# Reordering the TensorE work in the peeled first trip of attention pass 0, pair 0: late f1 projections against the attention tiles

A Trainium2 kernel in raw Bass, reviewed for correctness before it was run.

## The reference

~~~python
import numpy as np
import jax
import jax.numpy as jnp
def _softmax(x, axis=-1):
    return jax.nn.softmax(x, axis=axis)
def _gelu(x):
    return jax.nn.gelu(x, approximate=True)
def _silu(x):
    return jax.nn.silu(x)
def _sigmoid(x):
    return jax.nn.sigmoid(x)
def _layernorm(x, axis=-1, eps=1e-05):
    m = jnp.mean(x, axis=axis, keepdims=True)
    v = jnp.var(x, axis=axis, keepdims=True)
    return (x - m) / jnp.sqrt(v + eps)
def _scatter_add(tgt, idx, src, axis=0):
    return tgt.at[idx].add(src)
def _segment_sum(src, seg, n):
    return jax.ops.segment_sum(src, seg, n)
kernel_name = 'mk_adj_resnorm_d4_adj_r2_817e0f'
def setup_inputs(seed: int=0):
    np.random.seed(seed)
    _w = jnp.asarray
    def _rec_inputs():
        import jax
        import jax.numpy as jnp
        _gk = jax.random.key(seed)
        x = -0.001003 + 1 * jax.random.normal(jax.random.fold_in(_gk, 1), (2048, 256), jnp.float32)
        _w = (1.0 + jnp.arange(2048, dtype=jnp.float32)) ** (-0.5)
        _w = _w / _w.mean()
        _pij = jnp.clip(0.0078125 * _w[:, None] * _w[None, :], 0.0, 1.0)
        _a = jax.random.uniform(jax.random.fold_in(_gk, 2), (2048, 2048)) < _pij
        _a = jnp.logical_or(_a, jnp.eye(2048, dtype=bool))
        _af = _a.astype(jnp.float32)
        adj = _af
        return (x, adj)
    x, adj = _rec_inputs()
    def _L0_gnn_setup():
        import jax, jax.numpy as jnp
        import numpy as np
        N, F, H = (1536, 256, 4)
        D = F // H
        ALPHA = 0.5
        EPS = 1e-06
        def _batchnorm(x, gamma, beta):
            m = jnp.mean(x, axis=0)
            v = jnp.var(x, axis=0)
            return (x - m) * jax.lax.rsqrt(v + EPS) * gamma + beta
        def _masked_softmax(scores, mask):
            s = jnp.where(mask, scores, -jnp.inf)
            att = jax.nn.softmax(s, axis=-1)
            return jnp.where(mask, att, 0.0)
        def _mlp_block(x, Wm, bm, g, b):
            h = jax.nn.elu(x @ Wm.T + bm) + x
            return _batchnorm(h, g, b)
        key = jax.random.key(seed)
        ks = jax.random.split(key, 12)
        X = jax.random.normal(ks[0], (N, F), dtype=jnp.float32)
        eye = jnp.eye(N, dtype=jnp.float32)
        local = (jax.random.uniform(ks[1], (N, N)) < 32.0 / N).astype(jnp.float32)
        local = jnp.clip(local + eye, 0.0, 1.0)
        longr = (jax.random.uniform(ks[2], (N, N)) < 16.0 / N).astype(jnp.float32)
        longr = jnp.clip(longr + eye, 0.0, 1.0)
        W = jax.random.normal(ks[3], (H, D, D), dtype=jnp.float32) * 0.1
        V = jax.random.normal(ks[4], (H, 2, D, 1), dtype=jnp.float32) * 0.1
        return {'X': X, 'local_pattern': local, 'long_range_pattern': longr, 'W': W, 'V': V, 'enc_bn_gamma': jnp.ones((F,), jnp.float32), 'enc_bn_beta': jnp.zeros((F,), jnp.float32), 'enc_mlp_W': jax.random.normal(ks[5], (F, F), dtype=jnp.float32) * 0.02, 'enc_mlp_b': jnp.zeros((F,), jnp.float32), 'enc_mlp_bn_gamma': jnp.ones((F,), jnp.float32), 'enc_mlp_bn_beta': jnp.zeros((F,), jnp.float32), 'dec_mlp_W': jax.random.normal(ks[6], (F, F), dtype=jnp.float32) * 0.02, 'dec_mlp_b': jnp.zeros((F,), jnp.float32), 'dec_mlp_bn_gamma': jnp.ones((F,), jnp.float32), 'dec_mlp_bn_beta': jnp.zeros((F,), jnp.float32)}
    _L0_gnn_all = _L0_gnn_setup()
    _L0_gnn_in = {k: v for k, v in _L0_gnn_all.items() if k in ('W', 'V', 'enc_bn_gamma', 'enc_bn_beta', 'enc_mlp_W', 'enc_mlp_b', 'enc_mlp_bn_gamma', 'enc_mlp_bn_beta', 'dec_mlp_W', 'dec_mlp_b', 'dec_mlp_bn_gamma', 'dec_mlp_bn_beta')}
    del _L0_gnn_all
    def _L1_gnn_setup():
        import jax, jax.numpy as jnp
        import numpy as np
        N = 4096
        DIN = 256
        DOUT = 256
        key = jax.random.key(seed)
        k1, k2, k3 = jax.random.split(key, 3)
        H_in = jax.random.normal(k1, (N, DIN), dtype=jnp.float32)
        u = jax.random.uniform(k2, (N, N), dtype=jnp.float32)
        upper = (u < 0.005).astype(jnp.float32)
        upper = jnp.triu(upper, k=1)
        A = upper + upper.T
        limit = np.sqrt(6.0 / (DIN + DOUT)).astype(np.float32)
        W = jax.random.uniform(k3, (DIN, DOUT), dtype=jnp.float32, minval=-limit, maxval=limit)
        return {'H_in': H_in, 'A': A, 'W': W}
    _L1_gnn_all = _L1_gnn_setup()
    _L1_gnn_in = {k: v for k, v in _L1_gnn_all.items() if k in ('W',)}
    del _L1_gnn_all
    def _L2_gnn_setup():
        import jax, jax.numpy as jnp
        import numpy as np
        N = 4096
        DIM_IN = 256
        DIM_Q = 256
        DIM_K = 256
        key = jax.random.key(seed)
        ks = jax.random.split(key, 9)
        s = 0.02
        return {'x': jax.random.normal(ks[0], (N, DIM_IN), dtype=jnp.float32), 'adj_matrix': jax.random.normal(ks[1], (N, N), dtype=jnp.float32), 'spatial_matrix': jax.random.normal(ks[2], (N, N), dtype=jnp.float32), 'Wq': jax.random.normal(ks[3], (DIM_IN, DIM_Q), dtype=jnp.float32) * s, 'bq': jax.random.normal(ks[4], (DIM_Q,), dtype=jnp.float32) * s, 'Wk': jax.random.normal(ks[5], (DIM_IN, DIM_K), dtype=jnp.float32) * s, 'bk': jax.random.normal(ks[6], (DIM_K,), dtype=jnp.float32) * s, 'Wv': jax.random.normal(ks[7], (DIM_IN, DIM_K), dtype=jnp.float32) * s, 'bv': jax.random.normal(ks[8], (DIM_K,), dtype=jnp.float32) * s}
    _L2_gnn_all = _L2_gnn_setup()
    _L2_gnn_in = {k: v for k, v in _L2_gnn_all.items() if k in ('Wq', 'bq', 'Wk', 'bk', 'Wv', 'bv')}
    del _L2_gnn_all
    def _L3_gnn_setup():
        import jax, jax.numpy as jnp
        import numpy as np
        EPS = 1e-08
        key = jax.random.key(seed)
        k1, k2, k3, k4 = jax.random.split(key, 4)
        N, IN, OUT = (4096, 256, 256)
        x = jax.random.normal(k1, (N, IN), dtype=jnp.float32)
        adj = jax.random.uniform(k2, (N, N), dtype=jnp.float32)
        W = jax.random.normal(k3, (OUT, IN), dtype=jnp.float32) * (1.0 / np.sqrt(IN))
        b = jax.random.normal(k4, (OUT,), dtype=jnp.float32) * 0.01
        return {'x': x, 'adj': adj, 'W': W, 'b': b}
    _L3_gnn_all = _L3_gnn_setup()
    _L3_gnn_in = {k: v for k, v in _L3_gnn_all.items() if k in ('W', 'b')}
    del _L3_gnn_all
    return {'x': x, 'adj': adj, 'L0_gnn_W': _L0_gnn_in['W'], 'L0_gnn_V': _L0_gnn_in['V'], 'L0_gnn_enc_bn_gamma': _L0_gnn_in['enc_bn_gamma'], 'L0_gnn_enc_bn_beta': _L0_gnn_in['enc_bn_beta'], 'L0_gnn_enc_mlp_W': _L0_gnn_in['enc_mlp_W'], 'L0_gnn_enc_mlp_b': _L0_gnn_in['enc_mlp_b'], 'L0_gnn_enc_mlp_bn_gamma': _L0_gnn_in['enc_mlp_bn_gamma'], 'L0_gnn_enc_mlp_bn_beta': _L0_gnn_in['enc_mlp_bn_beta'], 'L0_gnn_dec_mlp_W': _L0_gnn_in['dec_mlp_W'], 'L0_gnn_dec_mlp_b': _L0_gnn_in['dec_mlp_b'], 'L0_gnn_dec_mlp_bn_gamma': _L0_gnn_in['dec_mlp_bn_gamma'], 'L0_gnn_dec_mlp_bn_beta': _L0_gnn_in['dec_mlp_bn_beta'], 'L1_gnn_W': _L1_gnn_in['W'], 'L2_gnn_Wq': _L2_gnn_in['Wq'], 'L2_gnn_bq': _L2_gnn_in['bq'], 'L2_gnn_Wk': _L2_gnn_in['Wk'], 'L2_gnn_bk': _L2_gnn_in['bk'], 'L2_gnn_Wv': _L2_gnn_in['Wv'], 'L2_gnn_bv': _L2_gnn_in['bv'], 'L3_gnn_W': _L3_gnn_in['W'], 'L3_gnn_b': _L3_gnn_in['b']}
def reference(x, adj, L0_gnn_W, L0_gnn_V, L0_gnn_enc_bn_gamma, L0_gnn_enc_bn_beta, L0_gnn_enc_mlp_W, L0_gnn_enc_mlp_b, L0_gnn_enc_mlp_bn_gamma, L0_gnn_enc_mlp_bn_beta, L0_gnn_dec_mlp_W, L0_gnn_dec_mlp_b, L0_gnn_dec_mlp_bn_gamma, L0_gnn_dec_mlp_bn_beta, L1_gnn_W, L2_gnn_Wq, L2_gnn_bq, L2_gnn_Wk, L2_gnn_bk, L2_gnn_Wv, L2_gnn_bv, L3_gnn_W, L3_gnn_b):
    import jax
    import jax.numpy as jnp
    def _L0_gnn_ref(X, local_pattern, long_range_pattern, W, V, enc_bn_gamma, enc_bn_beta, enc_mlp_W, enc_mlp_b, enc_mlp_bn_gamma, enc_mlp_bn_beta, dec_mlp_W, dec_mlp_b, dec_mlp_bn_gamma, dec_mlp_bn_beta):
        import jax, jax.numpy as jnp
        import numpy as np
        N, F, H = (1536, 256, 4)
        D = F // H
        ALPHA = 0.5
        EPS = 1e-06
        def _batchnorm(x, gamma, beta):
            m = jnp.mean(x, axis=0)
            v = jnp.var(x, axis=0)
            return (x - m) * jax.lax.rsqrt(v + EPS) * gamma + beta
        def _masked_softmax(scores, mask):
            s = jnp.where(mask, scores, -jnp.inf)
            att = jax.nn.softmax(s, axis=-1)
            return jnp.where(mask, att, 0.0)
        def _mlp_block(x, Wm, bm, g, b):
            h = jax.nn.elu(x @ Wm.T + bm) + x
            return _batchnorm(h, g, b)
        n = X.shape[0]
        Xh = X.reshape(n, H, D).transpose(1, 0, 2)
        Xw = jnp.einsum('hnd,hde->hne', Xh, W)
        f1 = jnp.einsum('hnd,hd->hn', Xw, V[:, 0, :, 0])
        f2 = jnp.einsum('hnd,hd->hn', Xw, V[:, 1, :, 0])
        sig = jax.nn.sigmoid(f1[:, :, None] + f2[:, None, :])
        lmask = (local_pattern != 0)[None]
        gmask = (long_range_pattern != 0)[None]
        local_att = _masked_softmax(local_pattern[None] * sig, lmask)
        long_att = _masked_softmax(long_range_pattern[None] * sig, gmask)
        att = ALPHA * long_att + (1.0 - ALPHA) * local_att
        Xa = jnp.einsum('hij,hjd->hid', att, Xw)
        Xc = Xa.transpose(1, 0, 2).reshape(n, F)
        Xn = _batchnorm(Xc, enc_bn_gamma, enc_bn_beta)
        emb = _mlp_block(Xn, enc_mlp_W, enc_mlp_b, enc_mlp_bn_gamma, enc_mlp_bn_beta)
        Yh = emb.reshape(n, H, D).transpose(1, 0, 2)
        Y = jnp.einsum('hij,hjd->hid', att, Yh)
        Y = jnp.einsum('hnd,hed->hne', Y, W)
        Yc = Y.transpose(1, 0, 2).reshape(n, F)
        Yc = jax.nn.elu(Yc)
        out = _mlp_block(Yc, dec_mlp_W, dec_mlp_b, dec_mlp_bn_gamma, dec_mlp_bn_beta)
        return out
    def _L1_gnn_ref(H_in, A, W):
        import jax, jax.numpy as jnp
        import numpy as np
        N = 4096
        DIN = 256
        DOUT = 256
        A_ = A + jnp.eye(A.shape[0], dtype=A.dtype)
        d_inv_sqrt = jax.lax.rsqrt(A_.sum(axis=1))
        A_norm = A_ * d_inv_sqrt[:, None] * d_inv_sqrt[None, :]
        H_out = jnp.matmul(jnp.matmul(A_norm, H_in), W)
        return jax.nn.relu(H_out)
    def _L2_gnn_ref(x, adj_matrix, spatial_matrix, Wq, bq, Wk, bk, Wv, bv):
        import jax, jax.numpy as jnp
        import numpy as np
        N = 4096
        DIM_IN = 256
        DIM_Q = 256
        DIM_K = 256
        query = x @ Wq + bq
        key = x @ Wk + bk
        value = x @ Wv + bv
        scale = 1.0 / jnp.sqrt(jnp.asarray(query.shape[-1], dtype=query.dtype))
        a = query @ key.T * scale
        a = a + adj_matrix + spatial_matrix
        attn = jax.nn.softmax(a, axis=-1)
        return attn @ value
    def _L3_gnn_ref(x, adj, W, b):
        import jax, jax.numpy as jnp
        import numpy as np
        EPS = 1e-08
        deg = adj.sum(axis=1)
        dis = (deg + EPS) ** (-0.5)
        a_norm = dis[:, None] * adj * dis[None, :]
        h = a_norm @ x
        return h @ W.T + b
    x = _layernorm(x + _L0_gnn_ref(x, adj, adj, L0_gnn_W, L0_gnn_V, L0_gnn_enc_bn_gamma, L0_gnn_enc_bn_beta, L0_gnn_enc_mlp_W, L0_gnn_enc_mlp_b, L0_gnn_enc_mlp_bn_gamma, L0_gnn_enc_mlp_bn_beta, L0_gnn_dec_mlp_W, L0_gnn_dec_mlp_b, L0_gnn_dec_mlp_bn_gamma, L0_gnn_dec_mlp_bn_beta), axis=-1)
    x = _layernorm(x + _L1_gnn_ref(x, adj, L1_gnn_W), axis=-1)
    x = _layernorm(x + _L2_gnn_ref(x, adj, adj, L2_gnn_Wq, L2_gnn_bq, L2_gnn_Wk, L2_gnn_bk, L2_gnn_Wv, L2_gnn_bv), axis=-1)
    x = _layernorm(x + _L3_gnn_ref(x, adj, L3_gnn_W, L3_gnn_b), axis=-1)
    return x
_drawn_inputs = setup_inputs
def setup_inputs(seed=0):
    import zlib
    import numpy as np
    out = dict(_drawn_inputs(seed))
    spreads = {'L0_gnn_enc_bn_gamma': (1.0, 0.2),
     'L0_gnn_enc_bn_beta': (0.0, 2.0),
     'L0_gnn_enc_mlp_b': (0.0, 0.8),
     'L0_gnn_enc_mlp_bn_gamma': (1.0, 0.2),
     'L0_gnn_enc_mlp_bn_beta': (0.0, 0.423),
     'L0_gnn_dec_mlp_b': (0.0, 0.706),
     'L0_gnn_dec_mlp_bn_gamma': (1.0, 0.2),
     'L0_gnn_dec_mlp_bn_beta': (0.0, 0.1)}
    factors = {'L2_gnn_Wq': 8.0, 'L2_gnn_bq': 8.0, 'L2_gnn_Wk': 8.0, 'L2_gnn_bk': 64.0, 'L3_gnn_b': 6.589}
    for name, (base, spread) in spreads.items():
        noise = np.random.default_rng([zlib.crc32(name.encode()), seed]).standard_normal(out[name].shape)
        drawn = base * np.exp(spread * noise) if base else spread * noise
        out[name] = jnp.asarray(drawn.astype(out[name].dtype))
    for name, factor in factors.items():
        out[name] = (out[name] * factor).astype(out[name].dtype)
    return out
~~~

## The kernel before

This version passed the check below.

Parts that the change does not touch are left out, as marked.

~~~python
from contextlib import ExitStack
import concourse.bass as bass
from concourse import mybir
ACT = mybir.ActivationFunctionType
ALU = mybir.AluOpType
AX = mybir.AxisListType
F32 = mybir.dt.float32
BF16 = mybir.dt.bfloat16
P = 128
N = 2048
F = 256
H = 4
D = F // H
NB = N // P
FB = F // P
CH = 512
NC = N // CH
BPC = CH // P
EPS_BN = 1e-6
EPS_LN = 1e-5
EPS_DEG = 1e-8
MOVING = 96
GB = BPC
NG = NB // GB
TINY = 1e-30
PER_BANK = 6
HEAD_BANKS = 3
W_ENC, W_DEC, W_L1, W_Q, W_K, W_V, W_L3 = range(7)
G_ENC, B_ENC, BIAS_ENC, G_ENC2, B_ENC2, BIAS_DEC, G_DEC, B_DEC, BIAS_Q, BIAS_K = range(10)
def gnn_stack(nc, x, xT, adjT, wbd, wtbd, v0rep, v1, weights, params, rows, out):
    with ExitStack() as ctx:
        def sb(name, shape, dt=F32):
            return ctx.enter_context(nc.sbuf_tensor(name, shape, dt))
        def sem(name):
            return ctx.enter_context(nc.semaphore(name))
# ... lines 36 to 104 left out
        ps = ctx.enter_context(nc.psum_tensor("ps", [P, 8, CH], F32))
# ... lines 106 to 158 left out
        PAIR = 2 * NB
        PASS = 2 * PAIR
# ... lines 161 to 179 left out
        def _(pool):
# ... lines 181 to 194 left out
            def moving(ps_no, pair):
                g0 = PASS * ps_no + PAIR * pair
                with pool.Fori(0, NB // 2) as m:
                    for k in range(4):
                        if g0 == 0:
                            pool.wait_ge(kept["xw"], 2 * m + (k // 2 + 1))
                        h = 2 * pair + k % 2
                        pool.wait_ge(att_free, 4 * m + (g0 + k + 1))
                        pool.tensor_copy(mov_s[:, k:k + 1, 0:D], yh[:, bass.ds(2 * m + k // 2, 1), h * D:(h + 1) * D])\
                            .then_inc(mov_ready, 1)
# ... lines 205 to 230 left out
            def q_copies(g):
                for t in range(GB):
                    if isinstance(g, int) and g * GB + t + 2 >= NB:
                        continue
                    pool.wait_ge(s_full, GB * g + (t + 1))
# ... lines 236 to 244 left out
        def _(act):
# ... lines 246 to 258 left out
            def attention(ps_no, pair, between=None):
                g0 = PASS * ps_no + PAIR * pair
                def two_tiles(m, k):
                    for t in (k, k + 1):
                        if g0 == 0 and isinstance(m, int) and k == 0:
                            if t:
                                keep_f1(1)
                            act.wait_ge(kept["f1"], NC * (t + 1))
                        h = 2 * pair + t % 2
                        act.wait_ge(att_free, 4 * m + (g0 + t + 1))
                        if g0 == 0:
                            act.wait_ge(f2_kept, 2 * m + (k // 2 + 1))
                        act.activation(att[:, t:t + 1, :], f1[:, h:h + 1, :], ACT.Tanh, scale=0.5,
                                       bias=f2_half[:, bass.ds(2 * m + k // 2, 1), h]).then_inc(tanh_done, 1)
                    act.wait_ge(tanh_done, 4 * m + (g0 + k + 2))
                    act.activation(att[:, k:k + 2, :], att[:, k:k + 2, :], ACT.Exp, scale=0.5).then_inc(exp_done, 2)
                peel = g0 == 0 or between is not None
                if peel:
                    two_tiles(0, 0)
                    if between is not None:
                        between()
                    two_tiles(0, 2)
# ... lines 281 to 294 left out
            def elu_parts(st, bias):
                nonlocal elu_n
                for k in range(8):
                    b = par[:, bias, k % FB:k % FB + 1] if bias is not None else 0.0
                    act.wait_ge(full[st], k + 1)
                    if elu_n >= 2:
# ... lines 301 to 358 left out
        def _(v):
# ... lines 360 to 379 left out
            def mask_tile(ps_no, pair, m, k):
                g0 = PASS * ps_no + PAIR * pair
                row = adj_t[:, bass.ds(2 * m + k // 2, 1), :]
                if g0 == 0 and k % 2 == 0:
                    v.wait_ge(adj_in[k // 2], 16 * m + 16)
                    v.tensor_copy(row, adj_row[:, k // 2:k // 2 + 1, :]).then_inc(adj_cast, 1)
                    v.wait_ge(adj_cast, 2 * m + (k // 2 + 1))
                v.wait_ge(exp_done, 4 * m + (g0 + k + 1))
                for o in (0, N // 2):
                    v.tensor_tensor(att[:, k:k + 1, o:o + N // 2], att[:, k:k + 1, o:o + N // 2],
                                    row[:, :, o:o + N // 2], ALU.mult).then_inc(mask_done, 1)
            def mask(ps_no, pair, first=0):
                first_way = ps_no == 0 and pair == 0
                for k in range(first, 4 if first or first_way else 0):
                    mask_tile(ps_no, pair, 0, k)
# ... lines 395 to 444 left out
            def elu_join(st, dst, residual, measure=False, heads_first=False):
                nonlocal elu_n
                for k in range(8):
# ... lines 448 to 454 left out
                    v.wait_ge(elu_free, elu_n)
                    if residual is not None:
                        ins = v.scalar_tensor_tensor(cols, cols, -1.0, residual[:, c, i * CH:(i + 1) * CH], ALU.add, ALU.add)
                    else:
                        ins = v.tensor_scalar(cols, cols, -1.0, None, ALU.add)
                    ins.then_inc(elu_done, 1)
                    if measure and k:
                        v.wait_ge(elu_done, elu_n - 1)
                        bn_measure(dst, k - 1)
# ... lines 464 to 514 left out
                v.tensor_scalar(ln_ve[:, slot, :], ln_mv[:, slot, :, 1], EPS_LN, None, ALU.add).then_inc(ln_var, 1)
            def ln_apply(ln, g, slot):
                v.wait_ge(ln_rstd, g + (NG * ln + 1))
                for t in range(GB):
                    row = x_now[:, bass.ds(GB * g + t, 1), :]
                    ins = v.tensor_scalar(row, row, ln_mv[:, slot, t, 0:1], ln_rs[:, slot, t:t + 1],
                                          ALU.subtract, ALU.mult)
                ins.then_inc(ln_done, 1)
            def cut_scale(cut, ln, g, rem):
                v.wait_ge(ln_done, g + (NG * ln + 1))
                v.tensor_tensor(rem, x_now[:, bass.ds(GB * g, GB), :],
                                dinv[:, cut, bass.ds(g, 1), :].rearrange("p a b -> p (a b)").unsqueeze(2).broadcast_to([P, GB, F]),
                                ALU.mult).then_inc(cut_rest[0], 1)
            def cut_less(cut, g, s, rem):
                v.wait_ge(part_ready[s - 1], g + (NG * cut + 1))
                v.tensor_tensor(rem, rem, parts[cut][s - 1][:, bass.ds(GB * g, GB), :], ALU.subtract).then_inc(cut_rest[s], 1)
            for t in range(NG + 4):
                if t < NG:
                    v.wait_ge(full["l0"], 2 * t + 2)
                    for b in range(GB):
                        o = (b % 2) * F
                        ins = v.bn_stats(ln_st[:, t % 2, b, :], ps[:, 2 * t + b // 2, o:o + F])
                    ins.then_inc(ln_stats, 1)
                    ln_measure(0, t, t % 2)
                if 0 <= t - 1 < NG:
                    cut_scale(0, 0, t - 1, rest[0][:, (t - 1) * GB:t * GB, :])
                if t < NG:
                    v.wait_ge(ln_rstd, t + 1)
                    v.scalar_tensor_tensor(ln_shift[:, t % 2, :], ln_mv[:, t % 2, :, 0], -1.0, ln_rs[:, t % 2, :],
                                           ALU.mult, ALU.mult).then_inc(ln_shift_ready, 1)
                for s in (1, 2):
                    g = t - 1 - s
                    if 0 <= g < NG:
                        cut_less(0, g, s, rest[0][:, g * GB:(g + 1) * GB, :])
            def gcn_tail(layer, ln):
                with v.Fori(0, NG) as g:
                    for t in range(GB):
                        z = ps[:, 2 + t // 2:3 + t // 2, (t % 2) * F:(t % 2) * F + F]
                        row = nodes[:, bass.ds(GB * g + t, 1), :]
                        d = dinv[:, layer, bass.ds(g, 1), t]
                        if t % 2 == 0:
                            v.wait_ge(full["z"], 2 * g + (8 * layer + t // 2 + 3))
                        if layer:
                            ins = v.scalar_tensor_tensor(row, z, d, row_s[:, 1:2, :], ALU.mult, ALU.add)
                        else:
                            ins = v.tensor_scalar(row, z, d, 0.0, ALU.mult, ALU.max)
                        if t % 2:
                            ins.then_inc(kept["z"], 1)
                    v.wait_ge(kept["z"], 2 * g + (8 * layer + 2 + 2))
                    rows_g = x_now[:, bass.ds(GB * g, GB), :]
                    v.tensor_tensor(rows_g, rows_g, nodes[:, bass.ds(GB * g, GB), :], ALU.add).then_inc(z_added, 1)
                    wait_apart(z_added, g + (NG * layer + 1))
                    for t in range(GB):
                        ins = v.bn_stats(ln_st[:, 0:1, t, :], x_now[:, bass.ds(GB * g + t, 1), :])
                    ins.then_inc(ln_stats, 1)
                    ln_measure(ln, g, 0)
                    ln_apply(ln, g, 0)
            gcn_tail(0, 1)
            self_loops(ALU.subtract)
            for k in range(16):
                i, c = divmod(k % 8, FB)
                dst = (feat_2 if k < 8 else feat_3)[:, c, i * CH:(i + 1) * CH]
                bank = chunk_bank(i) + c
                v.wait_ge(full["qk"], k + 1)
                if k < 8:
                    ins = v.tensor_scalar(dst, ps[:, bank, :], par[:, BIAS_Q, c:c + 1], 1.0 / 16, ALU.add, ALU.mult)
                else:
                    ins = v.tensor_scalar(dst, ps[:, bank, :], par[:, BIAS_K, c:c + 1], None, ALU.add)
                ins.then_inc(kept["qk"], 1)
            def keep_values(k):
                v.wait_ge(full["v"], k + 1)
                v.tensor_tensor(nodes[:, 2 * k:2 * k + 2, :], ps[:, 4 + k % 4, :].rearrange("p (b f) -> p b f", b=2),
                                row_s[:, 0:1, :].broadcast_to([P, 2, F]), ALU.add).then_inc(kept["v"], 1)
            def row_max(ib, b):
                v.wait_ge(s_full, ib + 1)
                v.tensor_reduce(neg_max[:, b:b + 1], ps[:, 0:4, :], AX.XY, ALU.max, negate=True).then_inc(max_ready, 1)
            def tail(ib, b):
                for q, bank in ((1, 5), (3, 4)):
                    v.wait_ge(t_full, 4 * ib + (q + 1))
                    v.tensor_copy(prob_t[:, b, q * BPC:(q + 1) * BPC, :],
                                  ps[:, bank, :].rearrange("p (k i) -> p k i", k=BPC)).then_inc(t_dve, 1)
            def finish(ib, t):
                v.wait_ge(p_ready, ib + 1)
                v.reciprocal(row_inv[:, bass.ds(ib, 1)], row_sum[:, bass.ds(ib, 1)]).then_inc(inv_ready, 1)
                v.wait_ge(o_full, ib + 1)
                v.wait_ge(inv_ready, ib + 1)
                v.scalar_tensor_tensor(x_now[:, bass.ds(ib, 1), :], ps[:, 7:8, 0:F], row_inv[:, bass.ds(ib, 1)],
                                       x_now[:, bass.ds(ib, 1), :], ALU.mult, ALU.add).then_inc(o_kept, 1)
                wait_apart(o_kept, ib + 1)
                ins = v.bn_stats(ln_st[:, 0:1, t, :], x_now[:, bass.ds(ib, 1), :])
                if t == GB - 1:
                    ins.then_inc(ln_stats, 1)
            def attend_group(g):
                for t in range(GB):
                    tail(GB * g + t, t % 2)
                    if not (isinstance(g, int) and t == GB - 1):
                        row_max(GB * g + (t + 1), (t + 1) % 2)
                    finish(GB * g + t, t)
                ln_measure(2, g, 0)
                ln_apply(2, g, 0)
                cut_scale(1, 2, g, rest[1])
                for s in range(3):
                    if s:
                        cut_less(1, g, s, rest[1])
                    v.wait_ge(cut_rest[s], g + (NG + 1))
                    v.tensor_copy(parts[1][s][:, bass.ds(GB * g, GB), :], rest[1]).then_inc(part_ready[s], 1)
            for k in range(4):
                keep_values(k)
            row_max(0, 0)
            for k in range(4, 8):
                keep_values(k)
            with v.Fori(0, NG - 1) as g:
                attend_group(g)
            attend_group(NG - 1)
            gcn_tail(1, 3)
        @block.tensor
        def _(pe):
            def feature_product(st, w, src, first=lambda k: None):
                for i in range(NC):
                    for e in range(FB):
                        k = i * FB + e
                        first(k)
                        for f in range(FB):
                            mm = pe.matmul(ps[:, k, :], w_all[:, w, f, e * P:(e + 1) * P],
                                           src[:, f, i * CH:(i + 1) * CH], start=f == 0, stop=f == FB - 1)
                        mm.then_inc(full[st], 1)
            def heads_to_features(st, ps_no):
                for c in range(FB):
                    for i in range(NC):
                        k = c * NC + i
                        pe.wait_ge(acc_kept, 4 * ps_no + (3 if k < HEAD_BANKS else 4))
                        if ps_no and k >= 6:
                            pe.wait_ge(kept["deg"], 2)
                        for t in range(BPC):
                            mm = pe.transpose(ps[:, k, t * P:(t + 1) * P],
                                              nodes[:, i * BPC + t, c * P:(c + 1) * P], ident[:])
                        mm.then_inc(full[st], 1)
            def to_nodes(st, src, first=lambda k: None):
                for k in range(8):
                    first(k)
                    for b in (2 * k, 2 * k + 1):
                        for c in range(FB):
                            mm = pe.transpose(ps[:, k, (b % 2) * F + c * P:(b % 2) * F + (c + 1) * P],
                                              src[:, c, b * P:(b + 1) * P], ident[:])
                    mm.then_inc(full[st], 1)
            pe.wait_ge(in_h, 64)
            for h in range(H):
                mm = pe.matmul(ps[:, 7, h * P:(h + 1) * P], wtbd_s[:, h // 2, :], v0_s[:, h, :], start=True, stop=True)
            mm.then_inc(full["wv"], 1)
            for c in range(FB):
                mm = pe.matmul(ps[:, 6, 2 * c:2 * c + 2], wtbd_s[:, c, :], v1_s[:, c, :], start=True, stop=True)
            mm.then_inc(full["wv"], 1)
            pe.wait_ge(in_x, 32)
            def f1_chunk(h, i, bank):
                pe.matmul(ps[:, bank, :], wv0_s[:, h, :], x_t[:, h // 2, i * CH:(i + 1) * CH],
                          start=True, stop=True).then_inc(full["f1"], 1)
            def xw_block(b):
                if b > 4:
                    pe.wait_ge(kept["xw"], b - 3)
                elif b:
                    pe.wait_ge(kept["f1"], b % 4 + 1)
                for c in range(FB):
                    mm = pe.matmul(ps[:, xw_bank(b), c * (P + 2):(c + 1) * (P + 2)], x_t[:, c, b * P:(b + 1) * P],
                                   wbd_x[:, c, :], start=True, stop=True)
                mm.then_inc(full["xw"], 1)
            pe.wait_ge(kept["wv"], 2)
            xw_block(0)
            for i in range(NC):
                f1_chunk(0, i, i)
            pe.wait_ge(kept["xw"], 1)
            for i in range(NC):
                f1_chunk(1, i, 4 + i)
            for b in range(1, NB):
                xw_block(b)
            def attend(ps_no, pair):
                wid = D + 1
                g0 = PASS * ps_no + PAIR * pair
                def open_banks(banks):
                    for b in banks:
                        pe.matmul(ps[:, b, :], zeros_b[:, 0:P], zeros_b[:], start=True, stop=True, skip_group_check=True)
                def tile(m, k):
                    pe.wait_ge(mov_ready, 4 * m + (g0 + k + 1))
                    for b in range(NB):
                        if b % (NB // 2) == 0:
                            pe.wait_ge(mask_done, 8 * m + (2 * (g0 + k) + b // (NB // 2) + 1))
                        o = (b % PER_BANK) * wid
                        mm = pe.matmul(ps[:, HEAD_BANKS * (k % 2) + b // PER_BANK, o:o + MOVING],
                                       att[:, k, b * P:(b + 1) * P], mov_s[:, k, :],
                                       start=False, stop=True, skip_group_check=True)
                    mm.then_inc(att_free, 1)
                def degrees(m):
                    for u in range(2):
                        for t in range(2):
                            mm = pe.matmul(ps[:, 6 + t, :], ones_b[:],
                                           adj_t[:, bass.ds(2 * m + u, 1), (2 * pair + t) * CH:(2 * pair + t + 1) * CH],
                                           start=False, stop=True, skip_group_check=True)
                    mm.then_inc(full["deg"], 1)
                for k in range(4):
                    if not g0 and k == 0:
                        pe.wait_ge(kept["xw"], NB)
                    if not g0 and k == 1:
                        pe.wait_ge(kept["f1"], 2 * NC)
                    if k < 2:
                        if g0:
                            pe.wait_ge(acc_kept, 2 * (2 * ps_no + pair - 1) + k + 1)
                        open_banks(range(HEAD_BANKS * k, HEAD_BANKS * (k + 1)))
                    tile(0, k)
                    if not g0:
                        for n in (2 * k, 2 * k + 1):
                            if k:
                                pe.wait_ge(f1_late, n - 1)
                            f1_chunk(2 + n // NC, n % NC, 6 + n % 2)
                if ps_no:
                    if pair:
                        pe.wait_ge(kept["deg"], 1)
                    open_banks((6, 7))
                    degrees(0)
                with pe.Fori(1, NB // 2) as m:
                    for k in range(4):
                        tile(m, k)
                    if ps_no:
                        degrees(m)
            pe.wait_ge(consts, 6)
            attend(0, 0)
            attend(0, 1)
            heads_to_features("xcT", 0)
            pe.wait_ge(in_w, 64)
            pe.wait_ge(kept["xcT"], 8)
            feature_product("enc", W_ENC, feat_1, first=lambda k: pe.wait_ge(bn_done, 2 * (k // 4) + 2))
            def emb_ready(k):
                pe.wait_ge(bn_done, 4 + 2 * (k // 4) + 2)
                pe.wait_ge(kept["enc"], k + 1)
            to_nodes("emb", feat_2, first=emb_ready)
            pe.wait_ge(kept["emb"], 8)
            attend(1, 0)
            attend(1, 1)
            heads_to_features("yT", 1)
            for c in range(FB):
                for i in range(NC):
                    pe.wait_ge(kept["yT"], c * NC + i + 1)
                    pe.matmul(ps[:, c * NC + i, :], wtbd_s[:, c, :], feat_1[:, c, i * CH:(i + 1) * CH],
                              start=True, stop=True).then_inc(full["yw"], 1)
            def dec_ready(k):
                pe.wait_ge(kept["yw"], k + 1)
                pe.wait_ge(elu_done, 8 + NC + k // FB + 1)
            feature_product("dec", W_DEC, feat_2, first=dec_ready)
            for k in range(8):
                pe.wait_ge(kept["dec"], k + 1)
                pe.matmul(ps[:, k, :], ident[:], x_now[:, 2 * k:2 * k + 2, :], start=True, stop=False,
                          skip_group_check=True)
            for k in range(8):
                pe.wait_ge(bn_done, 8 + 2 * (k // 4) + 2)
                for b in (2 * k, 2 * k + 1):
                    for c in range(FB):
                        o = (b % 2) * F + c * P
                        mm = pe.matmul(ps[:, k, o:o + P], feat_1[:, c, b * P:(b + 1) * P], ident[:],
                                       start=False, stop=True, skip_group_check=True)
                mm.then_inc(full["l0"], 1)
            def gcn(layer, w):
                def ax_part(m, c, s, j):
                    return pe.matmul(ps[:, c, :], parts[layer][s][:, j, c * P:(c + 1) * P],
                                     adj_t[:, j, bass.ds(m * CH, CH)], start=s == 0 and j == 0,
                                     stop=j == NB - 1 and s == 2, skip_group_check=True)
                def ax(m, c):
                    pe.wait_ge(kept["ax"], FB * m + (8 * layer + c + 1))
                    for s in range(3):
                        for j in range(NB):
                            mm = ax_part(m, c, s, j)
                    mm.then_inc(full["ax"], 1)
                def z(m):
                    pe.wait_ge(kept["ax"], FB * m + (8 * layer + 2 + 2))
                    for k in range(2):
                        pe.wait_ge(kept["z"], 2 * m + (8 * layer + k + 1))
                        for b in (2 * k, 2 * k + 1):
                            for f in range(FB):
                                mm = pe.matmul(ps[:, 2 + k, (b % 2) * F:(b % 2) * F + F], ax_chunk[:, f, b * P:(b + 1) * P],
                                               w_all[:, w, f, :], start=f == 0, stop=f == FB - 1)
                        mm.then_inc(full["z"], 1)
                pe.wait_ge(kept["ax"], 8 * layer + 2)
                for g in range(NG):
                    for s in range(3):
                        pe.wait_ge(part_ready[s], NG * layer + g + 1)
                        for c in range(FB):
                            for j in range(g * GB, (g + 1) * GB):
                                mm = ax_part(0, c, s, j)
                            if g == NG - 1 and s == 2:
                                mm.then_inc(full["ax"], 1)
                with pe.Fori(0, NC - 1) as m:
                    ax(m + 1, 0)
                    z(m)
                    ax(m + 1, 1)
                z(NC - 1)
            pe.wait_ge(ln_done, 1)
            pe.wait_ge(loops_set, 2)
            gcn(0, W_L1)
            def x2_chunk(i):
                pe.wait_ge(ln_done, NG + i + 1)
                for c in range(FB):
                    for t in range(BPC):
                        mm = pe.transpose(ps[:, chunk_bank(i) + c, t * P:(t + 1) * P],
                                          x_now[:, i * BPC + t, c * P:(c + 1) * P], ident[:])
                    mm.then_inc(full["x2T"], 1)
            def qk_chunk(w, i, first):
                for e in range(FB):
                    first(i * FB + e)
                    for f in range(FB):
                        mm = pe.matmul(ps[:, chunk_bank(i) + e, :], w_all[:, w, f, e * P:(e + 1) * P],
                                       feat_1[:, f, i * CH:(i + 1) * CH], start=f == 0, stop=f == FB - 1)
                    mm.then_inc(full["qk"], 1)
            def value_blocks(ks):
                for k in ks:
                    if k < 4:
                        pe.wait_ge(kept["qk"], 8 + k + 1)
                    else:
                        pe.wait_ge(kept["v"], k - 3)
                    for b in (2 * k, 2 * k + 1):
                        for f in range(FB):
                            mm = pe.matmul(ps[:, 4 + k % 4, (b % 2) * F:(b % 2) * F + F], feat_1[:, f, b * P:(b + 1) * P],
                                           w_all[:, W_V, f, :], start=f == 0, stop=f == FB - 1)
                    mm.then_inc(full["v"], 1)
            for i in range(NC - 1):
                x2_chunk(i)
            for i in range(NC - 1):
                qk_chunk(W_Q, i, lambda k: pe.wait_ge(kept["x2T"], FB * (k // FB + 1)))
            x2_chunk(NC - 1)
            qk_chunk(W_Q, NC - 1, lambda k: pe.wait_ge(kept["x2T"], 8))
            for i in range(NC):
                qk_chunk(W_K, i, lambda k: pe.wait_ge(kept["qk"], k + 1))
            def scores(ib, b, free):
                pe.wait_ge(q_ready, ib + 1)
                if free:
                    pe.wait_ge(p_ready, ib)
                for jc in range(NC):
                    for f in range(FB):
                        pe.matmul(ps[:, jc, :], q_blk[:, b, f, :], feat_3[:, f, jc * CH:(jc + 1) * CH],
                                  start=f == 0, stop=False, skip_group_check=True)
                    for t in range(BPC):
                        mm = pe.matmul(ps[:, jc, t * P:(t + 1) * P], adj_t[:, jc * BPC + t, bass.ds(ib * P, P)],
                                       two_b[:], start=False, stop=True, skip_group_check=True)
                mm.then_inc(s_full, 1)
            def values(ib, b, first=False):
                pe.wait_ge(p_ready, ib + 1)
                for q, bank in enumerate((4, 5, 6, 4)):
                    if q == 3:
                        pe.wait_ge(t_act, 2 * ib + 1)
                    elif not first:
                        if q == 1:
                            pe.wait_ge(t_dve, 2 * ib - 1)
                        elif q == 0:
                            pe.wait_ge(t_dve, 2 * ib)
                        else:
                            pe.wait_ge(t_act, 2 * ib)
                    for t in range(BPC):
                        j = q * BPC + t
                        mm = pe.transpose(ps[:, bank, t * P:(t + 1) * P], prob[:, b, j * P:(j + 1) * P], ident[:])
                    mm.then_inc(t_full, 1)
                if not first:
                    pe.wait_ge(o_kept, ib)
                for q in range(NC):
                    pe.wait_ge(t_act if q % 2 == 0 else t_dve, 2 * ib + (q // 2 + 1))
                    for t in range(BPC):
                        j = q * BPC + t
                        mm = pe.matmul(ps[:, 7, 0:F], prob_t[:, b, j, :], nodes[:, j, :],
                                       start=j == 0, stop=j == NB - 1)
                mm.then_inc(o_full, 1)
            value_blocks(range(4))
            pe.wait_ge(kept["qk"], 16)
            pe.wait_ge(loops_set, 4)
            scores(0, 0, False)
            value_blocks(range(4, 8))
            scores(1, 1, True)
            pe.wait_ge(kept["v"], 8)
            values(0, 0, first=True)
            with pe.Fori(0, NB // 2 - 1) as m:
                scores(2 * m + 2, 0, True)
                values(2 * m + 1, 1)
                scores(2 * m + 3, 1, True)
                values(2 * m + 2, 0)
            values(NB - 1, 1)
            pe.wait_ge(o_kept, NB)
            gcn(1, W_L3)
def kernel(x, adj, L0_gnn_W, L0_gnn_V, L0_gnn_enc_bn_gamma, L0_gnn_enc_bn_beta, L0_gnn_enc_mlp_W,
           L0_gnn_enc_mlp_b, L0_gnn_enc_mlp_bn_gamma, L0_gnn_enc_mlp_bn_beta, L0_gnn_dec_mlp_W,
           L0_gnn_dec_mlp_b, L0_gnn_dec_mlp_bn_gamma, L0_gnn_dec_mlp_bn_beta, L1_gnn_W,
           L2_gnn_Wq, L2_gnn_bq, L2_gnn_Wk, L2_gnn_bk, L2_gnn_Wv, L2_gnn_bv, L3_gnn_W, L3_gnn_b):
    import numpy as np
    import concourse.bacc as bacc
    from concourse.bass_utils import run_bass_kernel_spmd
    W, V = np.asarray(L0_gnn_W), np.asarray(L0_gnn_V)
    wbd = np.zeros((FB, P, P), W.dtype)
    wtbd = np.zeros((FB, P, P), W.dtype)
    v0rep = np.zeros((H, P, P), V.dtype)
    v1 = np.zeros((FB, P, 2), V.dtype)
    for h in range(H):
        c, r = divmod(h, 2)
        rows = slice(r * D, (r + 1) * D)
        wbd[c, rows, rows] = W[h]
        wtbd[c, rows, rows] = W[h].T
        v0rep[h, rows, :] = V[h, 0]
        v1[c, rows, r] = V[h, 1, :, 0]
    def blocks(w):
        return np.asarray(w).reshape(FB, P, F).transpose(1, 0, 2)
    weights = np.stack([blocks(np.asarray(L0_gnn_enc_mlp_W).T), blocks(np.asarray(L0_gnn_dec_mlp_W).T),
                        blocks(L1_gnn_W), blocks(L2_gnn_Wq), blocks(L2_gnn_Wk), blocks(L2_gnn_Wv),
                        blocks(np.asarray(L3_gnn_W).T)], axis=1)
    params = np.stack([np.asarray(a).reshape(FB, P).T for a in (
        L0_gnn_enc_bn_gamma, L0_gnn_enc_bn_beta, L0_gnn_enc_mlp_b, L0_gnn_enc_mlp_bn_gamma,
        L0_gnn_enc_mlp_bn_beta, L0_gnn_dec_mlp_b, L0_gnn_dec_mlp_bn_gamma, L0_gnn_dec_mlp_bn_beta,
        L2_gnn_bq, L2_gnn_bk)], axis=1)
    rows = np.stack([np.broadcast_to(np.asarray(a), (P, F)) for a in (L2_gnn_bv, L3_gnn_b)], axis=1)
    x, adj = np.asarray(x), np.asarray(adj)
    arrays = {k: np.ascontiguousarray(a) for k, a in dict(
        x=x, xT=x.T, adjT=adj.T, wbd=wbd, wtbd=wtbd, v0rep=v0rep, v1=v1, weights=weights,
        params=params, rows=rows).items()}
    nc = bacc.Bacc("TRN2", target_bir_lowering=False, num_devices=1)
    aps = {k: nc.dram_tensor("in_" + k, a.shape, mybir.dt.from_np(a.dtype), kind="ExternalInput").ap()
           for k, a in arrays.items()}
    out = nc.dram_tensor("out", (N, F), F32, kind="ExternalOutput").ap()
# ... lines 933 to 936 left out
~~~

## The change

In the first trip of the first attention pass, TensorE also computes the f1 projections of heads 2 and 3, two 512-column chunks per tile, into banks 6 and 7. The change issues each pair of chunks before the attention tile instead of after it, so TensorE has work while the tanh, exp and mask of that tile are still running. The wait that frees the banks of head 1's f1 moves up to the first tile, because banks 6 and 7 are now written before any tile has run.

~~~diff
--- before.py
+++ after.py
@@ -711,20 +711,19 @@
                     mm.then_inc(full["deg"], 1)
                 for k in range(4):
                     if not g0 and k == 0:
                         pe.wait_ge(kept["xw"], NB)
-                    if not g0 and k == 1:
                         pe.wait_ge(kept["f1"], 2 * NC)
                     if k < 2:
                         if g0:
                             pe.wait_ge(acc_kept, 2 * (2 * ps_no + pair - 1) + k + 1)
                         open_banks(range(HEAD_BANKS * k, HEAD_BANKS * (k + 1)))
-                    tile(0, k)
                     if not g0:
                         for n in (2 * k, 2 * k + 1):
                             if k:
                                 pe.wait_ge(f1_late, n - 1)
                             f1_chunk(2 + n // NC, n % NC, 6 + n % 2)
+                    tile(0, k)
                 if ps_no:
                     if pair:
                         pe.wait_ge(kept["deg"], 1)
                     open_banks((6, 7))
~~~

## The check

The check is the build for the chip, then a run in the instruction-level simulator with its race detector on. The run must end, and the outputs must be finite and agree with the reference within bounds. The ways it can end:

A. it passes
B. a data race: two accesses to the same memory (SBUF, PSUM or DRAM) that nothing orders, a PSUM bank conflict among them
C. a semaphore race: a wait that different increments can meet, or an increment or clear that is not ordered with a wait and can change what the wait sees
D. deadlock or hang: instructions wait on each other for ever, whether the build finds the cycle, the simulator stops, or the run times out
E. NaN or inf turns up in an output or on the way
F. wrong values: finite, but they differ from the reference by more than the check allows
G. a read of memory that was never written or still holds another tile's data, or an access out of bounds
H. the build refuses the kernel: no space, an operand or instruction that the hardware rules do not allow, or a check of the builder such as low-precision accumulation
I. the chip stops the program with an error

## The review, before the run

Only the TensorE stream inside `attend(0, 0)` changes. `not g0` holds for no other call, because g0 is 32, 64 and 96 there. The matmuls, operands and increments are the same; only their order differs.

**Banks 6 and 7, first use.** Chunks n = 0 and 1 write banks 6 and 7 with no `f1_late` wait. The last data there is head 1's f1 chunks 2 and 3, written by `f1_chunk(1, i, 4 + i)`. Before the change, the mask wait inside `tile(0, 0)` protected them indirectly. Now `pe.wait_ge(kept["f1"], 2 * NC)` runs at k == 0 ahead of the chunks, and 8 means that all eight early chunks were copied. The wv products, also in banks 6 and 7, are covered by `kept["wv"]` at 2. From `xw_block`'s waits, blocks 1 to 15 appear to rotate over banks 0 to 3. Block 0 is released by `kept["xw"]` at 1, and all blocks by `NB` at k == 0.

**Can the earlier `kept["f1"]` wait block?** ACT produces head 1's copies in `keep_f1(1)`, between the tanh of tiles 0 and 1. That copy needs only f1 chunks that TensorE issued before `attend`. ACT also waits for `att_free` at 1 and `f2_kept` at 1, and neither needs a tile. The exp covers two tiles at once (`tanh_done` at 2), so mask 0 already required `kept["f1"]` at 8. The wait adds no new edge to a cycle.

**Banks 6 and 7, reuse.** Chunk n waits for `f1_late` at n − 1, meaning chunk n − 2 in the same bank has been copied. The values are 1, 2 at k = 1, then 3, 4, then 5, 6. These are unchanged.

**Deadlock through `f1_late`.** This place deserves the least trust, because the copies of the late chunks are not shown. The new order is c0 c1 t0, c2 c3 t1, c4 c5 t2, c6 c7 t3. Tile 1 now sits behind `f1_late` at 2, and tile 3 behind 6. A cycle would need the copy of chunk 0 or 1 to wait for tile 1, or a later copy to wait for its corresponding tile.

- The ACT and mask work of trip 0 waits for `att_free` only up to 4. The formula `4 * m + (g0 + k + 1)` on four slots implies four starting credits. As far as `att_free` goes, all four masks of trip 0 can therefore finish with no tile done.
- If VectorE copies the chunks among the masks, which the peeled `first_way` loop suggests, then m0, copies 0 and 1, m1, copies 2 and 3 fits the new order. Doing all masks first also fits. Copying chunk 0 before m0 would have hung the old order.
- If ACT copies them after `two_tiles(0, 2)`, those copies need only the chunks.
- Only a copy placed behind trip 1's tanh (`att_free` at 5 or 6) could break. The loops appear to run trip 1 onward as a hardware `Fori`, so such a placement is unlikely.

**Accumulation state.** `open_banks` writes zeros to banks 0 to 2 or 3 to 5 with `start=True`. The chunks that now fall between it and the tile use `start=True` in banks 6 and 7 only. On the Trainium skill's page "PSUM — Partial Sum Buffer", a first matmul clears written-bits only in its own bank, so the tile's `start=False` sums still land on the opened zeros.

**Opening banks 3 to 5 at k = 1.** Head 1's f1 used banks 4 and 5. The `kept["f1"]` wait has moved earlier in the same in-order stream, so it still precedes this.

**Counts.** `full["f1"]` still reaches 16 in the same chunk order. `att_free` still gains one per tile, and its value after tile k is unchanged. Waits by Pool and ACT see the same sequences.

**SBUF operands.** `wv0_s` and `x_t` are read earlier than before, and both were already in use by the early chunks. The late copies go to heads 2 and 3 of `f1`, while trip 0 reads heads 0 and 1.

**Numerics and build.** No shape, dtype or operand changes.

A 92%, B 2%, C 1%, D 4%, E 0%, F 1%, G 0%, H 0%, I 0%.

Forecast: A

## The result

The version passed the check.

## An earlier try

An earlier version of this change failed with a data race:

~~~text
PsumBankConflict: PSUM bank conflict (core 0): PE WRITE(ps) and the earlier Activation READ(ps) both use PSUM bank 6, partitions 0-31, and nothing orders them: the earlier instruction is Activation instruction #10 and engine PE is only synchronized with Activation instructions through #6. Two engines may not access one 2048-byte PSUM bank within the same 32-partition quadrant at the same time, reads included and whether or not their bytes overlap (here partitions 0-127 on Activation and 0-127 on PE): the bank is one single-ported RAM per partition and the hardware does not arbitrate. On trn2 the NEFF runs to completion and NRT reports TRAINIUM_NC_ERROR_TYPE_PSUM_COLLISION (NRT_EXEC_COMPLETED_WITH_ERR, code 1004), a colliding read can return corrupted data and a colliding Activation or DVE write is mostly dropped; measured for every pairing of a PE write, an Activation read or write and a DVE read or write in one block, clean across quadrants and across banks. Order the two with a semaphore wait, or put them on different banks. (neuron-cc's scheduler fences such pairs, in a pass concourse does not run; Tile serializes the accesses to each PSUM bank.)
[cut]
~~~

From that version to this one:

~~~diff
--- before.py
+++ after.py
@@ -706,19 +706,18 @@
                     for u in range(2):
                         for t in range(2):
                             mm = pe.matmul(ps[:, 6 + t, :], ones_b[:],
                                            adj_t[:, bass.ds(2 * m + u, 1), (2 * pair + t) * CH:(2 * pair + t + 1) * CH],
                                            start=False, stop=True, skip_group_check=True)
                     mm.then_inc(full["deg"], 1)
                 for k in range(4):
                     if not g0 and k == 0:
                         pe.wait_ge(kept["xw"], NB)
-                    if not g0 and k == 1:
                         pe.wait_ge(kept["f1"], 2 * NC)
                     if k < 2:
                         if g0:
                             pe.wait_ge(acc_kept, 2 * (2 * ps_no + pair - 1) + k + 1)
                         open_banks(range(HEAD_BANKS * k, HEAD_BANKS * (k + 1)))
                     if not g0:
                         for n in (2 * k, 2 * k + 1):
                             if k:
                                 pe.wait_ge(f1_late, n - 1)
~~~

## Which parts matter

Each of these was run through the same check:

- the change without its part at lines 715 to 715 (from `if not g0 and k == 1:`) of the kernel before: failed with a data race ("PsumBankConflict: PSUM bank conflict (core 0): PE WRITE(ps) and the earlier Activation READ(ps) both use PSUM bank 6, partitions 0-31, and nothing orders them: the earlier instruction is Activation instruction #10 and engine PE is only synchronized with Activation instructions through #6. Two engines may not access one 2048-byte PSUM bank within the same 32-partition quadrant at the same time, reads included and whether or not their bytes overlap (here partitions 0-127 on Activation and 0-127 on PE): the bank is one single-ported RAM per partition and th")
- the change without its part at lines 721 to 721 (from `tile(0, k)`) of the kernel before: failed with a data race ("RaceCondition: Single-core race (core 0) / WRITE(mov_s) without proper synchronization with prior op READ(mov_s) which is PE instruction #75, but this WRITE is only synchronized with PE instructions through #65. / Prior Instruction I-2439 :  PE Matmult out=[dt.float32@ps_set+577:[[4096, 128], [1, 96]]] in=[dt.float32@mov_s_set:[[384, 128], [1, 96]], dt.float32@big_set+896:[[8192, 128], [1, 128]]] start_tensor_calc=False stop_tensor_calc=True tile_size=(128, 128) tile_position=(0, 0) ")
- the change without its part at lines 727 to 727 (from `if ps_no:`) of the kernel before: deadlocked ("DeadlockException: Deadlock detected! / simulate(): machine quiescent with 6 timeline(s) still parked — deadlock: /   core 0 I-1197: parked on SemWait { wait: SyncWait { sync_type: semaphore, id: 147, ant_name: Some("exp_done"), wait_mode: sem_ge_reg, wait_value: None, wait_reg: Some("DVE_tmp_1194") }, receive_overhead_ns: 7 }")

## Why

The change keeps every TensorE instruction of the first trip and alters only its order: the two f1 chunks of each k now precede `tile(0, k)`. Three things must hold.

**Banks 6 and 7 at k = 0.** The last data there is head 1's f1, written by `f1_chunk(1, i, 4 + i)` at i = 2 and 3.

In the old order the first late chunks came after `tile(0, 0)`. That tile waits on `mask_done`, the mask waits on `exp_done`, and the exp follows `act.wait_ge(kept["f1"], NC * (t + 1))` at t = 1, which is 8. The tile's own wait therefore covered head 1's copies, and the explicit wait could sit at k == 1.

In the new order no tile precedes the chunks. Before `attend`, TensorE waits on `kept["f1"]` only in `xw_block`, with `b % 4 + 1` for b = 1 to 4, so at most 4. That is head 0 alone. The cover is now `pe.wait_ge(kept["f1"], 2 * NC)` at k == 0.

The earlier try decides this point. It had the new order but kept `if not g0 and k == 1:`, and it failed with a PSUM bank conflict on bank 6 between a PE write and an Activation read. Leaving that part out of the final change gives the same report.

**No new cycle from the earlier wait.** Activation reaches its own wait for 8 between the tanh of tiles 0 and 1, before any tile is needed, and TensorE has issued those chunks before `attend`. The exp of tiles 0 and 1 needs both tanh, so `mask_done` for tile 0 already implied the 8. The passing run confirms that it does not block.

**Each tile exactly once.** `att_free` counts finished tiles, and Pool and Activation refill slots by it.

With `tile(0, k)` at both the old and the new place, the run failed with a race: a write of `mov_s` not ordered after a TensorE read of it. Every tile of the peeled first trip then adds two, so the count can release a slot whose reader is still running.

With the call at neither place, the run deadlocked. In code order, TensorE reaches its first tile at m = 1 and waits for `mov_ready` at 5. Pool would give that only after `att_free` at 5. Activation's tanh of that tile also waits for `att_free` at 5, so VectorE's mask behind it waits on `exp_done`, the wait in the report. In the printed code, only tiles raise `att_free` past its starting credits. That there are four is inferred from the waits 1 to 4 of trip 0; the line that gives them is left out.

**What rests on less.** The reuse of banks 6 and 7 by later chunks is guarded by `pe.wait_ge(f1_late, n - 1)`, which the change does not touch. The copies that raise `f1_late` are left out, so the pass shows that their place suits the new order but not why. A run with a weaker `f1_late` wait or a `kept["f1"]` wait below 8 was not run. Whether the new order is faster is not shown.

## On a chip

No chip run is shown. The Trainium skill's PSUM page says the hardware does not arbitrate two engines on one bank and quadrant but raises a collision error, so a run on a chip depends on the same semaphore order that the simulator's race detector accepted. Real timing, and the agreement of values on silicon, remain open.

## The review in hindsight

The forecast was right. The step that decided it was the first one: the review saw that the mask wait inside `tile(0, 0)` had protected banks 6 and 7 indirectly, that the reorder removes this cover, and that `pe.wait_ge(kept["f1"], 2 * NC)` at k == 0 restores it because "8 means that all eight early chunks were copied". The earlier try failed on exactly this wait.

It also checked that the earlier wait adds no edge to a cycle, from the exp that covers two tiles at once, and that `att_free` still gains one per tile. The runs with the tile call doubled or missing show why that count matters.

One small gap: the review did not work out what TensorE would have known without the moved wait. `xw_block` waits for `kept["f1"]` only up to 4, so head 1's copies would have been unordered. It gave its least trust to `f1_late`, whose copies are left out; that was reasonable. The runs show that the moved `kept["f1"]` wait is needed; none of them varied `f1_late`.

## What to carry to other kernels

When work moves ahead of an instruction in one engine's stream, list every wait inside the instruction it passes, since a buffer may have been protected only through that chain. Then find the highest semaphore value the engine has already waited for at the new place and compare it with the copies that must be finished, bank by bank. After moving a call that increments a free count, check that it is issued exactly once: here a second call gave a race on the refilled buffer, and a missing one a deadlock.
